# A change to a kernel

A Trainium2 kernel in raw Bass. Each change is traced through the code before it is run; then its result is given, and at the end why.

## The inputs

The reference program's inputs, by name, type and shape:

~~~text
L0_attn_x: float32 [1, 2048, 128]
L0_attn_Wq: float32 [128, 1024]
L0_attn_bq: float32 [1024]
L0_attn_Wk: float32 [128, 1024]
L0_attn_bk: float32 [1024]
L0_attn_Wv: float32 [128, 1024]
L0_attn_bv: float32 [1024]
L0_attn_Wo: float32 [1024, 128]
L0_attn_bo: float32 [128]
L0_ffn_gate_w: float32 [128, 8]
L0_ffn_w1: float32 [8, 128, 512]
L0_ffn_b1: float32 [8, 512]
L0_ffn_w2: float32 [8, 512, 128]
L0_ffn_b2: float32 [8, 128]
~~~

## The kernel

This version passes the check below. Parts that the changes do not touch are left out, as marked.

~~~python
import math
from contextlib import ExitStack
import numpy as np
import concourse.bass as bass
from concourse import mybir
ALU = mybir.AluOpType
ACT = mybir.ActivationFunctionType
F32 = mybir.dt.float32
F32R = mybir.dt.float32r
U32 = mybir.dt.uint32
P = 128
T, D = 2048, 128
H, DH = 16, 64
HD = H * DH
E, F = 8, 512
EPS = 1e-5
DEN_MIN = 1e-6
NC = T // P
SC = 4
NS = NC // SC
ST = SC * P
NP = H // 2
VW = DH + 1
CS = 2 * VW
GH = 4
NG = H // GH
FB = F // P
EJ = 2
QK_JOBS = 2 * NP
KN_JOBS = 2 * SC
# ... lines 31 to 36 stand in the diff
    with ExitStack() as ctx:
        def sb(name, shape, dt=F32):
            return ctx.enter_context(nc.sbuf_tensor(name, shape, dt))
        def sem(name):
            return ctx.enter_context(nc.semaphore(name))
        ps = ctx.enter_context(nc.psum_tensor("ps", [P, 8, 512], F32))
        x_sb = sb("x_sb", [P, NC, D])
        w_hi = [sb(f"w_hi{k}", [P, HD], F32R) for k in range(3)]
        w_lo = [sb(f"w_lo{k}", [P, HD], F32R) for k in range(3)]
        wo_sb = sb("wo_sb", [P, NP, D])
        gate_sb = sb("gate_sb", [P, E])
        gate_hi = sb("gate_hi", [P, E], F32R)
        gate_lo = sb("gate_lo", [P, E], F32R)
        brows = sb("brows", [2 * NP + E * FB, P])
        bcols = sb("bcols", [P, 2 * NP + E * FB])
        bv_all = sb("bv_all", [P, HD])
        bo_all = sb("bo_all", [P, D])
        b2_sb = sb("b2_sb", [E, D])
        rot = sb("rot", [P, 2, NC])
        mask = sb("mask", [P, 2 * P])
        ident = sb("ident", [P, P])
        iota = sb("iota", [P, E])
        neg_half = sb("neg_half", [P, NC])
        mv = sb("mv", [P, NC, 2])
        st6 = sb("st6", [P, NC, 6])
        rstd = sb("rstd", [P, NC])
        veps = sb("veps", [P, NC])
        xh = sb("xh", [P, SC, D])
        xT_hi = sb("xT_hi", [P, ST], F32R)
        xT_lo = sb("xT_lo", [P, ST], F32R)
        qT = sb("qT", [P, NP, ST])
        kT = sb("kT", [P, NP, ST])
        kn = sb("kn", [P, SC, HD])
        w_in = [kn[:, k, :] for k in range(3)]
        vb = sb("vb", [P, 2, HD // 2])
        vcs = sb("vcs", [P, SC, H, 2, VW])
        cs4 = sb("cs4", [P, 2, SC])
        am = sb("am", [P, 2, 2, 2 * P])
        state = sb("state", [P, NP, CS])
        tc = sb("tc", [P, 2, 2, GH // 2, VW])
        tcs = sb("tcs", [P, 2, H, VW])
        rden = sb("rden", [P, 2, H])
        dmax = sb("dmax", [P, 2, H])
        on = sb("on", [P, 2, H, DH])
        oT = sb("oT", [P, 2, NP, P])
        x2 = sb("x2", [P, SC, D])
# ... lines 83 to 86 left out
        yh = sb("yh", [P, SC, D])
        yT_hi = sb("yT_hi", [P, ST], F32R)
        yT_lo = sb("yT_lo", [P, ST], F32R)
        yTall = sb("yTall", [P, 2, T], F32R)
        lg = sb("lg", [P, SC, E])
        top = sb("top", [P, SC, E])
        idx = sb("idx", [P, SC, E], U32)
        idxf = sb("idxf", [P, SC, 2])
        holder = sb("holder", [P, 1])
        gap = sb("gap", [P, SC])
        th = sb("th", [P, SC])
        wts = sb("wts", [P, 2, SC])
        hot = sb("hot", [P, SC, E])
        comb = sb("comb", [P, SC, E])
        comb_all = sb("comb_all", [P, NC, E])
        combT = sb("combT", [E, SC, P])
        w1_in = sb("w1_in", [P, EJ, F])
        w1_hi = w_hi[0][:].rearrange("p (j f) -> p j f", j=EJ)
        w1_lo = w_lo[0][:].rearrange("p (j f) -> p j f", j=EJ)
        b1_now = sb("b1_now", [P, EJ * FB])
        w2_sb = sb("w2_sb", [P, EJ, FB, D])
        hT = qT[:].rearrange("p (a b) t -> p a b t", a=2)
        acc = x_sb
        x_in = [sem(f"x_in{k}") for k in range(NS)]
        c_in = sem("c_in")
        wl_in = [sem(f"wl_in{k}") for k in range(3)]
        brow_in = sem("brow_in")
        memsets = sem("memsets")
        bT_ps = sem("bT_ps")
        bT_ok = sem("bT_ok")
        whi_ok = sem("whi_ok")
# ... lines 118 to 124 stand in the diff
        xTlo_ok = sem("xTlo_ok")
        big_ps = sem("big_ps")
        big_ok = sem("big_ok")
        v_ps = sem("v_ps")
        v_add = sem("v_add")
        v_cos = sem("v_cos")
        v_sin = sem("v_sin")
        cs_ok = sem("cs_ok")
        vone = sem("vone")
        sc_ps = sem("sc_ps")
        am_ok = sem("am_ok")
        o_ps = sem("o_ps")
        tc_ok = sem("tc_ok")
        tcs_ok = sem("tcs_ok")
        st_ok = sem("st_ok")
        rden_ok = sem("rden_ok")
        on_ok = sem("on_ok")
        oT_ps = sem("oT_ps")
        oT_ok = sem("oT_ok")
        wo_ps = sem("wo_ps")
        x2_ok = sem("x2_ok")
        var2 = sem("var2")
        rstd2_ok = sem("rstd2_ok")
        yh_ok = sem("yh_ok")
        yT_ps = sem("yT_ps")
        yThi_ok = sem("yThi_ok")
        yTlo_ok = sem("yTlo_ok")
        yT_all = sem("yT_all")
        lg_ps = sem("lg_ps")
        gap_ok = sem("gap_ok")
        th_ok = sem("th_ok")
        comb_ok = sem("comb_ok")
        cT_ps = sem("cT_ps")
        cT_ok = sem("cT_ok")
        b2_ps = sem("b2_ps")
        acc0_ok = sem("acc0_ok")
        w1_load = [sem(f"w1_load{j}") for j in range(EJ)]
        w2_load = [sem(f"w2_load{j}") for j in range(EJ)]
        w1hi_ok = sem("w1hi_ok")
        w1lo_ok = sem("w1lo_ok")
        b1_ok = sem("b1_ok")
        h_ps = sem("h_ps")
        h_ok = sem("h_ok")
        y_ps = sem("y_ps")
        y_ok = sem("y_ok")
        stored = sem("stored")
        block = ctx.enter_context(nc.Block())
        f32 = lambda ap: ap.bitcast(F32)
        @block.sync
# ... lines 174 to 181 stand in the diff
            sp.dma_start(wo_sb[:], Wo.rearrange("(b p) n -> p b n", p=P)).then_inc(c_in, 16)
            for j in range(EJ):
                sp.dma_start(w1_in[:, j, :], w1[j]).then_inc(w1_load[j], 16)
                sp.dma_start(w2_sb[:, j, :, :], w2[j].rearrange("(b p) d -> p b d", p=P)).then_inc(w2_load[j], 16)
            with sp.Fori(1, E // EJ) as i:
                for j in range(EJ):
                    sp.wait_ge(w1hi_ok, i * EJ + (j + 1 - EJ))
                    sp.wait_ge(w1lo_ok, i * EJ + (j + 1 - EJ))
                    sp.dma_start(w1_in[:, j, :], w1[bass.ds(i * EJ + j, 1), :, :].rearrange("e d f -> d (e f)")
                                 ).then_inc(w1_load[j], 16)
                    sp.wait_ge(y_ps, i * STEPS + (j + 1 - EJ) * NS)
                    sp.dma_start(w2_sb[:, j, :, :], w2[bass.ds(i * EJ + j, 1), :, :].rearrange("e (b p) d -> p (e b) d", p=P)
                                 ).then_inc(w2_load[j], 16)
            ov = out.rearrange("a (c p) d -> p (a c) d", p=P)
            for k in range(NS):
                sp.wait_ge(y_ok, E * NS - NS + k + 1)
                sp.dma_start(ov[:, k * SC:(k + 1) * SC, :], acc[:, k * SC:(k + 1) * SC, :]).then_inc(stored, 16)
            sp.wait_ge(stored, 16 * NS)
        @block.gpsimd
        def _(pool):
            pool.memset(neg_half[:], -0.5).then_inc(memsets, 1)
            pool.memset(state[:], 0.0).then_inc(memsets, 1)
            pool.wait_ge(memsets, 2)
            for k in range(NS):
# ... lines 206 to 225 stand in the diff
            act.dma_start(brows[NP:2 * NP, :], bk.rearrange("(r p) -> r p", p=P)).then_inc(brow_in, 16)
            act.dma_start(brows[2 * NP:, :], b1.rearrange("e (b p) -> (e b) p", p=P)).then_inc(brow_in, 16)
            act.dma_start(ident[:], c_ident).then_inc(brow_in, 16)
            act.dma_start(rot[:], c_rot.rearrange("p (a c) -> p a c", a=2)).then_inc(c_in, 16)
            act.dma_start(mask[:], c_mask).then_inc(c_in, 16)
            act.dma_start(bv_all[:], bv.rearrange("(a n) -> a n", a=1).broadcast_to([P, HD])).then_inc(c_in, 16)
            act.dma_start(bo_all[:], bo.rearrange("(a n) -> a n", a=1).broadcast_to([P, D])).then_inc(c_in, 16)
# ... lines 233 to 254 stand in the diff
                                   ACT.Copy).then_inc(big_ok, 1)
                    act.wait_ge(v_add, i * V_JOBS + m + 1)
                    if m == 0:
                        act.wait_ge(cs_ok, i + 1)
# ... lines 259 to 270 stand in the diff
                    if n >= 2:
                        act.wait_ge(tcs_ok, i * GROUPS + n - 1)
                    act.activation(tc[:, n % 2, :, :, :],
# ... lines 274 to 288 stand in the diff
                for j in range(EJ):
                    act.wait_ge(w1_load[j], i * 16 + 16)
                    act.activation(w1_hi[:, j, :], w1_in[:, j, :], ACT.Copy).then_inc(w1hi_ok, 1)
                for n in range(STEPS):
                    j = n // NS
                    if n >= 2:
                        act.wait_ge(y_ps, i * STEPS + n - 1)
                    for b in range(FB):
                        act.wait_ge(h_ps, (i * STEPS + n) * FB + b + 1)
                        bank = (n * FB + b) % 4
                        act.activation(hT[:, n % 2, b, :], ps[:, bank, :], ACT.Gelu,
                                       bias=b1_now[:, j * FB + b:j * FB + b + 1]).then_inc(h_ok, 1)
# ... lines 301 to 443 stand in the diff
                    dve.wait_ge(w1hi_ok, i * EJ + j + 1)
                    dve.tensor_tensor(w1_lo[:, j, :], w1_in[:, j, :], f32(w1_hi[:, j, :]), ALU.subtract
                                      ).then_inc(w1lo_ok, 1)
                for n in range(STEPS):
                    j, s = n // NS, n % NS
                    dve.wait_ge(y_ps, i * STEPS + n + 1)
                    for c in range(SC):
                        k = s * SC + c
                        last = dve.scalar_tensor_tensor(
                            out=acc[:, k, :], in0=ps[:, 6 + n % 2, c * D:(c + 1) * D],
                            scalar=comb_all[:, k, bass.ds(i * EJ + j, 1)], in1=acc[:, k, :],
                            op0=ALU.mult, op1=ALU.add)
                    last.then_inc(y_ok, 1)
# ... lines 457 to 488 stand in the diff
                        pe.wait_ge(v_add, i * V_JOBS + m - 1)
                    split3(ps[:, 4 + m % 2, :], (xT_hi, xT_lo), (w_hi[2], w_lo[2]),
                           lambda t: t[:, c * P:(c + 1) * P], lambda t: t[:, half * 512:half * 512 + 512]
                           ).then_inc(v_ps, 1)
                    j = QK_JOBS + m
                    pe.wait_ge(big_ok, i * BIG_JOBS + j - 3)
                    for q in range(4):
# ... lines 496 to 586 stand in the diff
                def hidden(n):
                    j, s = n // NS, n % NS
                    if s == 0:
                        pe.wait_ge(w1lo_ok, i * EJ + j + 1)
                        pe.wait_ge(w1hi_ok, i * EJ + j + 1)
                    for b in range(FB):
                        k = n * FB + b
                        if k >= 4:
                            pe.wait_ge(h_ok, i * STEPS * FB + k - 3)
                        split3(ps[:, k % 4, :], (w1_hi, w1_lo), (0, 1),
                               lambda t: t[:, j, b * P:(b + 1) * P], lambda t: yTall[:, t, s * ST:(s + 1) * ST]
                               ).then_inc(h_ps, 1)
                def down(n):
                    j = n // NS
                    pe.wait_ge(h_ok, (i * STEPS + n + 1) * FB)
                    if n % NS == 0:
                        pe.wait_ge(w2_load[j], i * 16 + 16)
                    if n >= 2:
                        pe.wait_ge(y_ok, i * STEPS + n - 1)
                    for c in range(SC):
                        for b in range(FB):
                            last = mm(ps[:, 6 + n % 2, c * D:(c + 1) * D], hT[:, n % 2, b, c * P:(c + 1) * P],
                                      w2_sb[:, j, b, :], start=(b == 0), stop=(b == FB - 1))
                    last.then_inc(y_ps, 1)
                for n in range(STEPS + 1):
# ... lines 612 to 618 left out
def shape_constants():
    angles = np.float32(math.pi / (2.0 * T)) * np.arange(T, dtype=np.float32)
    rot = np.stack([np.cos(angles), np.sin(angles)]).astype(np.float32)
    rot = np.ascontiguousarray(rot.reshape(2, NC, P).transpose(2, 0, 1).reshape(P, 2 * NC))
    mask = np.tile(np.triu(np.ones((P, P), np.float32)), (1, 2))
    iota = np.tile(np.arange(E, dtype=np.float32), (P, 1))
    return {"c_rot": rot, "c_mask": mask, "c_ident": np.eye(P, dtype=np.float32), "c_iota": iota}
def kernel(**inputs):
# ... lines 627 to 633 left out
    out = nc.dram_tensor("out", (1, T, D), F32, kind="ExternalOutput").ap()
# ... lines 635 to 637 left out
~~~

## The check

Each version is built for the chip and then run in the instruction-level simulator with its race detector on. The run must end, and the outputs must be finite and agree with the reference within bounds. A version can fail by a data race, a semaphore race, a deadlock, NaN or inf, wrong values, a read of memory that it has not written, or a refusal by the build. The simulator fills memory that was never written with NaN and refuses most reads of bytes that still belong to an earlier tile. The race detector takes semaphore waits and drains, with what follows from them, as order. Queue order serves between TensorE's matmuls and transposes, except in the row-tile case below; on another engine it does not order a compute instruction's write after an earlier compute instruction's read, whatever the distance. It also counts as data races, when nothing orders them, two engines on one PSUM bank and 32-partition quadrant, reads included; two matmuls from different row tiles of one tiling mode into one bank and quadrant; and two Pool instructions in which different Q7 cores both read or both write the same 16 partitions, the cores being counted from each operand's start partition. A wait on an engine's compute instruction covers its earlier compute instructions. Most reads of SBUF or PSUM bytes last written under another tensor's name are refused, padding included.

## Change 1, to the kernel above

~~~diff
--- before.py
+++ after.py
@@ -31,6 +31,7 @@
 BIG_JOBS = QK_JOBS + KN_JOBS
 V_JOBS = 2 * SC
 GROUPS = SC * NG
+YT_AT, TANH_AT = 11, 2
 STEPS = EJ * NS
 def moe_block(nc, x, Wq, bq, Wk, bk, Wv, bv, Wo, bo, gate_w, w1, b1, w2, b2,
               c_rot, c_mask, c_ident, c_iota, out):
@@ -118,7 +119,17 @@
         wlo_ok = sem("wlo_ok")
         var1 = sem("var1")
         rstd1_ok = sem("rstd1_ok")
-        dve_step = sem("dve_step")
+        bn1_ok = sem("bn1_ok")
+        mv1_ok = sem("mv1_ok")
+        x2_open = sem("x2_open")
+        dmax_ok = sem("dmax_ok")
+        bn2_ok = sem("bn2_ok")
+        mv2_ok = sem("mv2_ok")
+        lg_ok = sem("lg_ok")
+        top_ok = sem("top_ok")
+        idx_ok = sem("idx_ok")
+        wts_ok = sem("wts_ok")
+        hot_ok = sem("hot_ok")
         xh_ok = sem("xh_ok")
         xT_ps = sem("xT_ps")
         xThi_ok = sem("xThi_ok")
@@ -174,8 +185,8 @@
         def _(sp):
             xv = x.rearrange("a (c p) d -> p (a c) d", p=P)
             sp.dma_start(x_sb[:, 0:SC, :], xv[:, 0:SC, :]).then_inc(x_in[0], 16)
+            sp.dma_start(w_in[1], Wk).then_inc(wl_in[1], 16)
             sp.dma_start(w_in[0], Wq).then_inc(wl_in[0], 16)
-            sp.dma_start(w_in[1], Wk).then_inc(wl_in[1], 16)
             sp.dma_start(w_in[2], Wv).then_inc(wl_in[2], 16)
             for k in range(1, NS):
                 sp.dma_start(x_sb[:, k * SC:(k + 1) * SC, :], xv[:, k * SC:(k + 1) * SC, :]).then_inc(x_in[k], 16)
@@ -206,20 +217,29 @@
                 pool.wait_ge(var1, k + 1)
                 pool.tensor_tensor(rstd[:, k * SC:(k + 1) * SC], veps[:, k * SC:(k + 1) * SC],
                                    neg_half[:, 0:SC], ALU.pow).then_inc(rstd1_ok, 1)
-            with pool.Fori(0, NS) as i:
-                for c in range(SC):
-                    pool.wait_ge(rden_ok, i * SC + c + 1)
-                    if c >= 2:
-                        pool.wait_ge(oT_ps, i * 2 * SC + 2 * (c - 1))
-                    pool.tensor_tensor(on[:, c % 2, :, :], tcs[:, c % 2, :, 0:DH],
-                                       rden[:, c % 2, :, None].broadcast_to([P, H, DH]), ALU.mult
-                                       ).then_inc(on_ok, 1)
+            def normalise(i, c):
+                pool.wait_ge(rden_ok, i * SC + c + 1)
+                if c >= 2:
+                    pool.wait_ge(oT_ps, i * 2 * SC + 2 * (c - 1))
+                pool.tensor_tensor(on[:, c % 2, :, :], tcs[:, c % 2, :, 0:DH],
+                                   rden[:, c % 2, :, None].broadcast_to([P, H, DH]), ALU.mult
+                                   ).then_inc(on_ok, 1)
+            def tail(i):
                 pool.wait_ge(var2, i + 1)
                 pool.tensor_tensor(rstd2[:], veps2[:], neg_half[:, 0:SC], ALU.pow).then_inc(rstd2_ok, 1)
                 pool.wait_ge(yThi_ok, i + 1)
                 pool.tensor_copy(yTall[:, 0, bass.ds(i * ST, ST)], f32(yT_hi[:])).then_inc(yT_all, 1)
                 pool.wait_ge(yTlo_ok, i + 1)
                 pool.tensor_copy(yTall[:, 1, bass.ds(i * ST, ST)], f32(yT_lo[:])).then_inc(yT_all, 1)
+            for c in range(SC):
+                normalise(0, c)
+            with pool.Fori(1, NS) as i:
+                tail(i - 1)
+                for c in range(SC):
+                    if c < 2:
+                        pool.wait_ge(oT_ps, (i - 1) * 2 * SC + 2 * (c + SC - 1))
+                    normalise(i, c)
+            tail(NS - 1)
         @block.scalar
         def _(act):
             act.dma_start(brows[0:NP, :], bq.rearrange("(r p) -> r p", p=P)).then_inc(brow_in, 16)
@@ -233,22 +253,32 @@
             act.dma_start(gate_sb[:], gate_w).then_inc(c_in, 16)
             act.dma_start(b2_sb[:], b2).then_inc(c_in, 16)
             act.dma_start(iota[:], c_iota).then_inc(c_in, 16)
-            for k in range(3):
+            for k in (1, 0, 2):
                 act.wait_ge(wl_in[k], 16)
                 act.activation(w_hi[k][:], w_in[k], ACT.Copy).then_inc(whi_ok, 1)
-            act.wait_ge(bT_ps, 1)
-            act.activation(bcols[:], ps[:, 6, 0:2 * NP + E * FB], ACT.Copy).then_inc(bT_ok, 1)
+                if k == 1:
+                    act.wait_ge(bT_ps, 1)
+                    act.activation(bcols[:], ps[:, 6, 0:2 * NP + E * FB], ACT.Copy).then_inc(bT_ok, 1)
+                    act.wait_ge(xT_ps, 1)
+                    act.activation(xT_hi[:], ps[:, 4, :], ACT.Copy).then_inc(xThi_ok, 1)
             act.wait_ge(c_in, 16 * 8)
             act.activation(gate_hi[:], gate_sb[:], ACT.Copy).then_inc(whi_ok, 1)
             act.wait_ge(bT_ok, 1)
-            with act.Fori(0, NS) as i:
-                act.wait_ge(xT_ps, i + 1)
-                act.activation(xT_hi[:], ps[:, 7, :], ACT.Copy).then_inc(xThi_ok, 1)
+            def turn_out(i, c):
+                for half in range(2):
+                    act.wait_ge(oT_ps, i * 2 * SC + 2 * c + half + 1)
+                    act.activation(oT[:, c % 2, half * 4:half * 4 + 4, :],
+                                   ps[:, 6 + half, :].rearrange("p (a b) -> p a b", b=P), ACT.Copy
+                                   ).then_inc(oT_ok, 1)
+            def front(i, tail):
                 for j in range(QK_JOBS):
                     act.wait_ge(big_ps, i * BIG_JOBS + j + 1)
                     dst = (kT if j < NP else qT)[:, j % NP, :]
                     col = (NP if j < NP else 0) + j % NP
                     act.activation(dst, ps[:, j % 4, :], ACT.Relu, bias=bcols[:, col:col + 1]).then_inc(big_ok, 1)
+                    if tail and j == YT_AT:
+                        act.wait_ge(yT_ps, i)
+                        act.activation(yT_hi[:], ps[:, 6, :], ACT.Copy).then_inc(yThi_ok, 1)
                 for m in range(KN_JOBS):
                     act.wait_ge(big_ps, i * BIG_JOBS + QK_JOBS + m + 1)
                     act.activation(kn[:, m // 2, (m % 2) * 512:(m % 2) * 512 + 512], ps[:, (QK_JOBS + m) % 4, :],
@@ -259,12 +289,13 @@
                     act.activation(vcs[:, m // 2, (m % 2) * 8:(m % 2) * 8 + 8, 0, 0:DH],
                                    vb[:, m % 2, :].rearrange("p (h d) -> p h d", d=DH), ACT.Copy,
                                    scale=cs4[:, 0, m // 2:m // 2 + 1]).then_inc(v_cos, 1)
-                def turn_out(c):
-                    for half in range(2):
-                        act.wait_ge(oT_ps, i * 2 * SC + 2 * c + half + 1)
-                        act.activation(oT[:, c % 2, half * 4:half * 4 + 4, :],
-                                       ps[:, 6 + half, :].rearrange("p (a b) -> p a b", b=P), ACT.Copy
-                                       ).then_inc(oT_ok, 1)
+                    if tail and m == TANH_AT:
+                        act.wait_ge(gap_ok, i)
+                        act.activation(th[:], gap[:], ACT.Tanh, scale=0.5).then_inc(th_ok, 1)
+            def comb_turned(i):
+                act.wait_ge(cT_ps, i + 1)
+                act.activation(combT[:], ps[0:E, 7, :].rearrange("p (a b) -> p a b", b=P), ACT.Copy).then_inc(cT_ok, 1)
+            def attention(i, tail):
                 for n in range(GROUPS):
                     c, g = n // NG, n % NG
                     act.wait_ge(o_ps, i * GROUPS + n + 1)
@@ -274,15 +305,24 @@
                                    ps[:, 2 + 2 * (n % 2):4 + 2 * (n % 2), 0:2 * CS]
                                    .rearrange("p a (b s v) -> p a b s v", b=2, s=2)[:, :, :, 0, :],
                                    ACT.Copy, scale=cs4[:, 0, c:c + 1]).then_inc(tc_ok, 1)
+                    if tail and n == 0:
+                        comb_turned(i - 1)
                     if g == 2 and c >= 1:
-                        turn_out(c - 1)
-                turn_out(SC - 1)
-                act.wait_ge(yT_ps, i + 1)
-                act.activation(yT_hi[:], ps[:, 6, :], ACT.Copy).then_inc(yThi_ok, 1)
-                act.wait_ge(gap_ok, i + 1)
-                act.activation(th[:], gap[:], ACT.Tanh, scale=0.5).then_inc(th_ok, 1)
-                act.wait_ge(cT_ps, i + 1)
-                act.activation(combT[:], ps[0:E, 7, :].rearrange("p (a b) -> p a b", b=P), ACT.Copy).then_inc(cT_ok, 1)
+                        turn_out(i, c - 1)
+            front(0, False)
+            attention(0, False)
+            with act.Fori(1, NS) as i:
+                turn_out(i - 1, SC - 1)
+                act.wait_ge(xT_ps, i + 1)
+                act.activation(xT_hi[:], ps[:, 4, :], ACT.Copy).then_inc(xThi_ok, 1)
+                front(i, True)
+                attention(i, True)
+            turn_out(NS - 1, SC - 1)
+            act.wait_ge(yT_ps, NS)
+            act.activation(yT_hi[:], ps[:, 6, :], ACT.Copy).then_inc(yThi_ok, 1)
+            act.wait_ge(gap_ok, NS)
+            act.activation(th[:], gap[:], ACT.Tanh, scale=0.5).then_inc(th_ok, 1)
+            comb_turned(NS - 1)
             with act.Fori(0, E // EJ) as i:
                 act.activation(b1_now[:], bcols[:, bass.ds(i * EJ * FB + 2 * NP, EJ * FB)], ACT.Copy).then_inc(b1_ok, 1)
                 act.wait_ge(b1_ok, i + 1)
@@ -301,143 +341,195 @@
                 act.wait_ge(h_ok, i * STEPS * FB + STEPS * FB)
         @block.vector
         def _(dve):
-            steps = [0]
-            def link(ins):
-                steps[0] += 1
-                ins.then_inc(dve_step, 1)
-                dve.wait_ge(dve_step, steps[0])
-            for k in range(NS):
+            def norm1_stats(k):
                 dve.wait_ge(x_in[k], 16)
                 for c in range(k * SC, (k + 1) * SC):
                     last = dve.bn_stats(st6[:, c, :], x_sb[:, c, :])
-                link(last)
+                last.then_inc(bn1_ok, 1)
+                dve.wait_ge(bn1_ok, k + 1)
                 for c in range(k * SC, (k + 1) * SC):
                     last = dve.bn_aggr(mv[:, c, :], st6[:, c, :])
-                link(last)
+                last.then_inc(mv1_ok, 1)
+                dve.wait_ge(mv1_ok, k + 1)
                 dve.tensor_scalar(veps[:, k * SC:(k + 1) * SC], mv[:, k * SC:(k + 1) * SC, 1], EPS, None, ALU.add
                                   ).then_inc(var1, 1)
-                if k < 3:
-                    dve.wait_ge(whi_ok, k + 1)
-                    dve.tensor_tensor(w_lo[k][:], w_in[k], f32(w_hi[k][:]), ALU.subtract).then_inc(wlo_ok, 1)
-            dve.wait_ge(whi_ok, 4)
-            dve.tensor_tensor(gate_lo[:], gate_sb[:], f32(gate_hi[:]), ALU.subtract).then_inc(wlo_ok, 1)
-            dve.wait_ge(rstd1_ok, NS)
-            dve.wait_ge(memsets, 2)
-            base = steps[0]
-            per = 0
-            with dve.Fori(0, NS) as i:
-                inner = [0]
-                PER = 12
-                def chain(ins):
-                    inner[0] += 1
-                    ins.then_inc(dve_step, 1)
-                    dve.wait_ge(dve_step, i * PER + base + inner[0])
+            def normed(i):
                 for c in range(SC):
                     dve.tensor_scalar(xh[:, c, :], x_sb[:, bass.ds(i * SC + c, 1), :].rearrange("p a d -> p (a d)"),
                                       mv[:, bass.ds(i * SC + c, 1), 0], rstd[:, bass.ds(i * SC + c, 1)],
                                       ALU.subtract, ALU.mult).then_inc(xh_ok, 1)
+            def low_half(k, count):
+                dve.wait_ge(whi_ok, count)
+                dve.tensor_tensor(w_lo[k][:], w_in[k], f32(w_hi[k][:]), ALU.subtract).then_inc(wlo_ok, 1)
+            def angles(i):
                 dve.tensor_copy(cs4[:], rot[:, :, bass.ds(i * SC, SC)]).then_inc(cs_ok, 1)
-                dve.wait_ge(xT_ps, i + 1)
+            def x_low(i):
                 dve.wait_ge(xThi_ok, i + 1)
-                dve.tensor_tensor(xT_lo[:], ps[:, 7, :], f32(xT_hi[:]), ALU.subtract).then_inc(xTlo_ok, 1)
+                dve.tensor_tensor(xT_lo[:], ps[:, 4, :], f32(xT_hi[:]), ALU.subtract).then_inc(xTlo_ok, 1)
+            def ones_columns(i):
                 dve.wait_ge(cs_ok, i + 1)
                 for c in range(SC):
                     for s in range(2):
                         last = dve.tensor_copy(vcs[:, c, :, s, DH], cs4[:, s, c:c + 1].broadcast_to([P, H]))
                 last.then_inc(vone, 1)
-                for m in range(V_JOBS):
-                    dve.wait_ge(v_ps, i * V_JOBS + m + 1)
-                    if m >= 2:
-                        dve.wait_ge(v_cos, i * V_JOBS + m - 1)
-                        dve.wait_ge(v_sin, i * V_JOBS + m - 1)
-                    dve.tensor_tensor(vb[:, m % 2, :], ps[:, 4 + m % 2, :], bv_all[:, (m % 2) * 512:(m % 2) * 512 + 512],
-                                      ALU.add).then_inc(v_add, 1)
-                    dve.wait_ge(v_add, i * V_JOBS + m + 1)
-                    dve.tensor_scalar(vcs[:, m // 2, (m % 2) * 8:(m % 2) * 8 + 8, 1, 0:DH],
-                                      vb[:, m % 2, :].rearrange("p (h d) -> p h d", d=DH),
-                                      cs4[:, 1, m // 2:m // 2 + 1], None, ALU.mult).then_inc(v_sin, 1)
-                def masked(n):
-                    dve.wait_ge(sc_ps, i * GROUPS + n + 1)
-                    if n >= 2:
-                        dve.wait_ge(o_ps, i * GROUPS + n - 1)
-                    dve.tensor_tensor(am[:, n % 2, :, :], ps[:, 0:2, 0:2 * P],
-                                      mask[:, None, :].broadcast_to([P, 2, 2 * P]), ALU.mult).then_inc(am_ok, 1)
-                def taken(n):
-                    c, g = n // NG, n % NG
-                    ob = ps[:, 2 + 2 * (n % 2):4 + 2 * (n % 2), :]
-                    if g == 0 and c >= 2:
-                        dve.wait_ge(on_ok, i * SC + c - 1)
-                    dve.wait_ge(tc_ok, i * GROUPS + n + 1)
-                    dve.tensor_tensor(state[:, 2 * g:2 * g + 2, :], ob[:, :, 2 * CS:3 * CS],
-                                      state[:, 2 * g:2 * g + 2, :], ALU.add).then_inc(st_ok, 1)
-                    for r in range(2):
-                        last = dve.scalar_tensor_tensor(
-                            out=tcs[:, c % 2, g * GH + r:(g + 1) * GH:2, :],
-                            in0=ob[:, r, 0:2 * CS].rearrange("p (b s v) -> p b s v", b=2, s=2)[:, :, 1, :],
-                            scalar=cs4[:, 1, c:c + 1], in1=tc[:, n % 2, r, :, :],
-                            op0=ALU.mult, op1=ALU.add)
-                    last.then_inc(tcs_ok, 1)
-                    if g == NG - 1:
-                        dve.wait_ge(tcs_ok, i * GROUPS + n + 1)
-                        chain(dve.tensor_scalar(dmax[:, c % 2, :], tcs[:, c % 2, :, DH], DEN_MIN, None, ALU.max))
-                        dve.reciprocal(rden[:, c % 2, :], dmax[:, c % 2, :]).then_inc(rden_ok, 1)
-                def residual(c):
-                    dve.wait_ge(wo_ps, i * SC + c + 1)
-                    dve.tensor_tensor(x2[:, c, :], ps[:, 7, 0:D], x2[:, c, :], ALU.add).then_inc(x2_ok, 1)
-                chain(dve.tensor_tensor(x2[:], x_sb[:, bass.ds(i * SC, SC), :],
-                                        bo_all[:, None, :].broadcast_to([P, SC, D]), ALU.add))
-                for n in range(GROUPS + 1):
-                    if n < GROUPS:
-                        masked(n)
-                    if n >= 1:
-                        taken(n - 1)
-                    if n % NG == 3 and n >= NG:
-                        residual(n // NG - 1)
-                residual(SC - 1)
+            def values(i, m):
+                dve.wait_ge(v_ps, i * V_JOBS + m + 1)
+                if m >= 2:
+                    dve.wait_ge(v_cos, i * V_JOBS + m - 1)
+                    dve.wait_ge(v_sin, i * V_JOBS + m - 1)
+                dve.tensor_tensor(vb[:, m % 2, :], ps[:, 4 + m % 2, :], bv_all[:, (m % 2) * 512:(m % 2) * 512 + 512],
+                                  ALU.add).then_inc(v_add, 1)
+                dve.wait_ge(v_add, i * V_JOBS + m + 1)
+                dve.tensor_scalar(vcs[:, m // 2, (m % 2) * 8:(m % 2) * 8 + 8, 1, 0:DH],
+                                  vb[:, m % 2, :].rearrange("p (h d) -> p h d", d=DH),
+                                  cs4[:, 1, m // 2:m // 2 + 1], None, ALU.mult).then_inc(v_sin, 1)
+            def masked(i, n):
+                dve.wait_ge(sc_ps, i * GROUPS + n + 1)
+                if n >= 2:
+                    dve.wait_ge(o_ps, i * GROUPS + n - 1)
+                dve.tensor_tensor(am[:, n % 2, :, :], ps[:, 0:2, 0:2 * P],
+                                  mask[:, None, :].broadcast_to([P, 2, 2 * P]), ALU.mult).then_inc(am_ok, 1)
+            def taken(i, n):
+                c, g = n // NG, n % NG
+                ob = ps[:, 2 + 2 * (n % 2):4 + 2 * (n % 2), :]
+                if g == 0 and c >= 2:
+                    dve.wait_ge(on_ok, i * SC + c - 1)
+                dve.wait_ge(tc_ok, i * GROUPS + n + 1)
+                dve.tensor_tensor(state[:, 2 * g:2 * g + 2, :], ob[:, :, 2 * CS:3 * CS],
+                                  state[:, 2 * g:2 * g + 2, :], ALU.add).then_inc(st_ok, 1)
+                for r in range(2):
+                    last = dve.scalar_tensor_tensor(
+                        out=tcs[:, c % 2, g * GH + r:(g + 1) * GH:2, :],
+                        in0=ob[:, r, 0:2 * CS].rearrange("p (b s v) -> p b s v", b=2, s=2)[:, :, 1, :],
+                        scalar=cs4[:, 1, c:c + 1], in1=tc[:, n % 2, r, :, :],
+                        op0=ALU.mult, op1=ALU.add)
+                last.then_inc(tcs_ok, 1)
+                if g == NG - 1:
+                    dve.wait_ge(tcs_ok, i * GROUPS + n + 1)
+                    dve.tensor_scalar(dmax[:, c % 2, :], tcs[:, c % 2, :, DH], DEN_MIN, None, ALU.max
+                                      ).then_inc(dmax_ok, 1)
+                    dve.wait_ge(dmax_ok, i * SC + c + 1)
+                    dve.reciprocal(rden[:, c % 2, :], dmax[:, c % 2, :]).then_inc(rden_ok, 1)
+            def residual(i, c):
+                dve.wait_ge(wo_ps, i * SC + c + 1)
+                dve.tensor_tensor(x2[:, c, :], ps[:, 7, 0:D], x2[:, c, :], ALU.add).then_inc(x2_ok, 1)
+            def norm2(i):
+                residual(i, SC - 1)
                 dve.wait_ge(x2_ok, i * SC + SC)
+                dve.memset(holder[:], 0.0)
                 for c in range(SC):
                     last = dve.bn_stats(st62[:, c, :], x2[:, c, :])
-                chain(last)
+                last.then_inc(bn2_ok, 1)
+                dve.wait_ge(bn2_ok, i + 1)
                 dve.memset(holder[:], 0.0)
                 for c in range(SC):
                     last = dve.bn_aggr(mv2[:, c, :], st62[:, c, :])
-                chain(last)
+                last.then_inc(mv2_ok, 1)
+                dve.wait_ge(mv2_ok, i + 1)
                 dve.tensor_scalar(veps2[:], mv2[:, :, 1], EPS, None, ALU.add).then_inc(var2, 1)
+            def normed2(i):
                 dve.wait_ge(rstd2_ok, i + 1)
                 for c in range(SC):
                     last = dve.tensor_scalar(yh[:, c, :], x2[:, c, :], mv2[:, c, 0:1], rstd2[:, c:c + 1],
                                              ALU.subtract, ALU.mult)
                 last.then_inc(yh_ok, 1)
-                dve.wait_ge(yT_ps, i + 1)
+            def y_low(i):
                 dve.wait_ge(yThi_ok, i + 1)
                 dve.tensor_tensor(yT_lo[:], ps[:, 6, :], f32(yT_hi[:]), ALU.subtract).then_inc(yTlo_ok, 1)
+            def best_two(i):
                 dve.wait_ge(lg_ps, i + 1)
-                chain(dve.tensor_copy(lg[:], ps[:, 7, 0:SC * E].rearrange("p (c e) -> p c e", e=E)))
+                dve.tensor_copy(lg[:], ps[:, 7, 0:SC * E].rearrange("p (c e) -> p c e", e=E)).then_inc(lg_ok, 1)
+                dve.wait_ge(lg_ok, i + 1)
                 dve.memset(holder[:], 0.0)
                 for c in range(SC):
                     last = dve.max(top[:, c, :], lg[:, c, :])
-                chain(last)
+                last.then_inc(top_ok, 1)
+                dve.wait_ge(top_ok, i + 1)
                 dve.tensor_tensor(gap[:], top[:, :, 0], top[:, :, 1], ALU.subtract).then_inc(gap_ok, 1)
                 for c in range(SC):
                     last = dve.max_index(idx[:, c, :], top[:, c, :], lg[:, c, :])
-                chain(last)
+                last.then_inc(idx_ok, 1)
+                dve.wait_ge(idx_ok, i + 1)
                 dve.tensor_copy(idxf[:], idx[:, :, 0:2])
+            def combine(i):
                 dve.wait_ge(th_ok, i + 1)
                 dve.tensor_scalar(wts[:, 0, :], th[:], 0.5, 0.5, ALU.mult, ALU.add)
-                chain(dve.tensor_scalar(wts[:, 1, :], th[:], -0.5, 0.5, ALU.mult, ALU.add))
-                for c in range(SC):
-                    last = dve.tensor_scalar(hot[:, c, :], iota[:], idxf[:, c, 1:2], wts[:, 1, c:c + 1],
-                                             ALU.is_equal, ALU.mult)
+                dve.tensor_scalar(wts[:, 1, :], th[:], -0.5, 0.5, ALU.mult, ALU.add).then_inc(wts_ok, 1)
+                dve.wait_ge(wts_ok, i + 1)
+                for c in range(SC):
+                    dve.tensor_scalar(hot[:, c, :], iota[:], idxf[:, c, 1:2], wts[:, 1, c:c + 1],
+                                      ALU.is_equal, ALU.mult)
                     last = dve.tensor_scalar(comb[:, c, :], iota[:], idxf[:, c, 0:1], wts[:, 0, c:c + 1],
                                              ALU.is_equal, ALU.mult)
-                chain(last)
+                last.then_inc(hot_ok, 1)
+                dve.wait_ge(hot_ok, i + 1)
                 dve.tensor_tensor(comb[:], comb[:], hot[:], ALU.add).then_inc(comb_ok, 1)
                 dve.wait_ge(comb_ok, i + 1)
                 dve.tensor_copy(comb_all[:, bass.ds(i * SC, SC), :], comb[:])
+            def open_sum(i):
                 dve.wait_ge(b2_ps, i + 1)
                 dve.tensor_tensor(acc[:, bass.ds(i * SC, SC), :], ps[:, 6, :].rearrange("p (c d) -> p c d", d=D),
                                   x2[:], ALU.add).then_inc(acc0_ok, 1)
-                assert inner[0] == PER, inner[0]
+            def open_residual(i):
+                dve.tensor_tensor(x2[:], x_sb[:, bass.ds(i * SC, SC), :],
+                                  bo_all[:, None, :].broadcast_to([P, SC, D]), ALU.add).then_inc(x2_open, 1)
+            def attention(i, tail):
+                for n in range(GROUPS + 1):
+                    if n < GROUPS:
+                        masked(i, n)
+                    if n == 1:
+                        if tail:
+                            open_sum(i - 1)
+                            dve.wait_ge(acc0_ok, i)
+                        open_residual(i)
+                        if not tail:
+                            for k in range(1, NS):
+                                norm1_stats(k)
+                    if n >= 1:
+                        taken(i, n - 1)
+                    if n % NG == 3 and n >= NG:
+                        if n // NG == 1:
+                            dve.wait_ge(x2_open, i + 1)
+                        residual(i, n // NG - 1)
+            norm1_stats(0)
+            low_half(1, 1)
+            dve.wait_ge(rstd1_ok, 1)
+            normed(0)
+            low_half(0, 2)
+            x_low(0)
+            low_half(2, 3)
+            dve.wait_ge(whi_ok, 4)
+            dve.tensor_tensor(gate_lo[:], gate_sb[:], f32(gate_hi[:]), ALU.subtract).then_inc(wlo_ok, 1)
+            angles(0)
+            ones_columns(0)
+            for m in range(V_JOBS):
+                values(0, m)
+            dve.wait_ge(memsets, 2)
+            attention(0, False)
+            dve.wait_ge(rstd1_ok, NS)
+            with dve.Fori(1, NS) as i:
+                normed(i)
+                angles(i)
+                x_low(i)
+                norm2(i - 1)
+                ones_columns(i)
+                normed2(i - 1)
+                y_low(i - 1)
+                values(i, 0)
+                values(i, 1)
+                best_two(i - 1)
+                values(i, 2)
+                values(i, 3)
+                combine(i - 1)
+                for m in range(4, V_JOBS):
+                    values(i, m)
+                attention(i, True)
+            norm2(NS - 1)
+            normed2(NS - 1)
+            y_low(NS - 1)
+            best_two(NS - 1)
+            combine(NS - 1)
+            open_sum(NS - 1)
             dve.wait_ge(acc0_ok, NS)
             with dve.Fori(0, E // EJ) as i:
                 for j in range(EJ):
@@ -457,32 +549,39 @@
         @block.tensor
         def _(pe):
             mm = pe.matmul
-            pe.wait_ge(brow_in, 16 * 4)
-            pe.transpose(ps[:, 6, 0:2 * NP + E * FB], brows[:], ident[0:2 * NP + E * FB, 0:2 * NP + E * FB]
-                         ).then_inc(bT_ps, 1)
-            pe.wait_ge(bT_ok, 1)
-            pe.wait_ge(c_in, 16 * 8)
             def split3(o, a, b, part_a, part_b):
                 mm(o, part_a(a[0]), part_b(b[0]), start=True, stop=False)
                 mm(o, part_a(a[0]), part_b(b[1]), start=False, stop=False)
                 return mm(o, part_a(a[1]), part_b(b[0]), start=False, stop=True)
-            with pe.Fori(0, NS) as i:
+            def turn_x(i):
                 for c in range(SC):
                     pe.wait_ge(xh_ok, i * SC + c + 1)
-                    last = pe.transpose(ps[:, 7, c * P:(c + 1) * P], xh[:, c, :], ident[:])
+                    last = pe.transpose(ps[:, 4, c * P:(c + 1) * P], xh[:, c, :], ident[:])
                 last.then_inc(xT_ps, 1)
+            def front(i, tail):
                 pe.wait_ge(xThi_ok, i + 1)
                 pe.wait_ge(xTlo_ok, i + 1)
                 for j in range(QK_JOBS):
                     w = 1 if j < NP else 0
-                    if j == 0:
-                        pe.wait_ge(whi_ok, 4)
-                        pe.wait_ge(wlo_ok, 4)
+                    if not tail and j == 0:
+                        pe.wait_ge(bT_ok, 1)
+                    if not tail and j % NP == 0:
+                        pe.wait_ge(whi_ok, 1 + j // NP)
+                        pe.wait_ge(wlo_ok, 1 + j // NP)
                     if j >= 4:
                         pe.wait_ge(big_ok, i * BIG_JOBS + j - 3)
                     b = j % NP
                     split3(ps[:, j % 4, :], (w_hi[w], w_lo[w]), (xT_hi, xT_lo),
                            lambda t: t[:, b * P:(b + 1) * P], lambda t: t[:]).then_inc(big_ps, 1)
+                    if tail and j == 2:
+                        project(i - 1, SC - 1)
+                    if tail and j == YT_AT:
+                        turn_y(i - 1)
+                if tail:
+                    gate(i - 1)
+                else:
+                    pe.wait_ge(whi_ok, 4)
+                    pe.wait_ge(wlo_ok, 4)
                 for m in range(V_JOBS):
                     c, half = m // 2, m % 2
                     if m >= 2:
@@ -496,91 +595,118 @@
                         last = pe.transpose(ps[:, j % 4, q * P:(q + 1) * P],
                                             kT[:, half * 4 + q, c * P:(c + 1) * P], ident[:])
                     last.then_inc(big_ps, 1)
+                    if tail and m == V_JOBS - 1:
+                        turn_comb(i - 1)
                 pe.wait_ge(big_ok, i * BIG_JOBS + BIG_JOBS)
                 pe.wait_ge(v_add, i * V_JOBS + V_JOBS)
-                def scores(n):
-                    c, g = n // NG, n % NG
-                    if n >= 1:
-                        pe.wait_ge(am_ok, i * GROUPS + n)
-                    for h in range(g * GH, (g + 1) * GH):
-                        r = slice(64 * (h % 2), 64 * (h % 2) + 64)
-                        col = (h % GH) // 2 * P
-                        last = mm(ps[:, h % 2, col:col + P], kT[r, h // 2, c * P:(c + 1) * P],
-                                  qT[r, h // 2, c * P:(c + 1) * P], start=True, stop=True)
-                    last.then_inc(sc_ps, 1)
-                def outputs(n):
-                    c, g = n // NG, n % NG
-                    pe.wait_ge(am_ok, i * GROUPS + n + 1)
-                    if n >= 2:
-                        pe.wait_ge(tcs_ok, i * GROUPS + n - 1)
-                        pe.wait_ge(st_ok, i * GROUPS + n - 1)
-                    if c >= 1:
-                        pe.wait_ge(st_ok, i * GROUPS + n - NG + 1)
-                    if g == 0:
-                        pe.wait_ge(v_cos, i * V_JOBS + 2 * c + 2)
-                        pe.wait_ge(v_sin, i * V_JOBS + 2 * c + 2)
-                        pe.wait_ge(vone, i + 1)
-                    for h in range(g * GH, (g + 1) * GH):
-                        q, r = h % GH // 2, h % 2
-                        mm(ps[:, 2 + 2 * (n % 2) + r, q * CS:(q + 1) * CS], am[:, n % 2, r, q * P:(q + 1) * P],
-                           vcs[:, c, h, :, :].rearrange("p s v -> p (s v)"), start=(q == 0), stop=False,
-                           skip_group_check=True)
-                    for h in range(g * GH, (g + 1) * GH):
-                        q, r = h % GH // 2, h % 2
-                        rows = slice(64 * r, 64 * r + 64)
-                        mm(ps[:, 2 + 2 * (n % 2) + r, q * CS:(q + 1) * CS], qT[rows, h // 2, c * P:(c + 1) * P],
-                           state[rows, h // 2, :], start=False, stop=True, skip_group_check=True)
-                    for h in range(g * GH, (g + 1) * GH):
-                        q, r = h % GH // 2, h % 2
-                        last = mm(ps[64 * r:64 * r + 64, 2 + 2 * (n % 2) + q, 2 * CS:3 * CS],
-                                  kn[:, c, h * DH:(h + 1) * DH], vcs[:, c, h, :, :].rearrange("p s v -> p (s v)"),
-                                  start=True, stop=True, skip_group_check=True)
-                    last.then_inc(o_ps, 1)
-                def turn_out(c):
-                    pe.wait_ge(on_ok, i * SC + c + 1)
-                    for half in range(2):
-                        if half == 1 and c >= 1:
-                            pe.wait_ge(x2_ok, i * SC + c)
-                        for q in range(4):
-                            pr = half * 4 + q
-                            last = pe.transpose(ps[:, 6 + half, q * P:(q + 1) * P],
-                                                on[:, c % 2, 2 * pr:2 * pr + 2, :].rearrange("p h d -> p (h d)"),
-                                                ident[:])
-                        last.then_inc(oT_ps, 1)
-                def project(c):
-                    pe.wait_ge(oT_ok, i * 2 * SC + 2 * c + 2)
-                    for pr in range(NP):
-                        last = mm(ps[:, 7, 0:D], oT[:, c % 2, pr, :], wo_sb[:, pr, :], start=(pr == 0), stop=(pr == NP - 1))
-                    last.then_inc(wo_ps, 1)
-                for n in range(GROUPS + 1):
-                    if n < GROUPS:
-                        scores(n)
-                    if n >= 1:
-                        outputs(n - 1)
-                    if n % NG == 2 and n >= NG:
-                        turn_out(n // NG - 1)
-                    if n % NG == 3 and n >= NG:
-                        project(n // NG - 1)
-                turn_out(SC - 1)
-                project(SC - 1)
+            def scores(i, n):
+                if n == 0:
+                    pe.wait_ge(c_in, 16 * 8)
+                c, g = n // NG, n % NG
+                if n >= 1:
+                    pe.wait_ge(am_ok, i * GROUPS + n)
+                for h in range(g * GH, (g + 1) * GH):
+                    r = slice(64 * (h % 2), 64 * (h % 2) + 64)
+                    col = (h % GH) // 2 * P
+                    last = mm(ps[:, h % 2, col:col + P], kT[r, h // 2, c * P:(c + 1) * P],
+                              qT[r, h // 2, c * P:(c + 1) * P], start=True, stop=True)
+                last.then_inc(sc_ps, 1)
+            def outputs(i, n):
+                c, g = n // NG, n % NG
+                pe.wait_ge(am_ok, i * GROUPS + n + 1)
+                if n >= 2:
+                    pe.wait_ge(tcs_ok, i * GROUPS + n - 1)
+                    pe.wait_ge(st_ok, i * GROUPS + n - 1)
+                if c >= 1:
+                    pe.wait_ge(st_ok, i * GROUPS + n - NG + 1)
+                if g == 0:
+                    pe.wait_ge(v_cos, i * V_JOBS + 2 * c + 2)
+                    pe.wait_ge(v_sin, i * V_JOBS + 2 * c + 2)
+                    pe.wait_ge(vone, i + 1)
+                vh = lambda h: vcs[:, c, h, :, :].rearrange("p s v -> p (s v)")
+                for h in range(g * GH, (g + 1) * GH):
+                    q, r = h % GH // 2, h % 2
+                    mm(ps[:, 2 + 2 * (n % 2) + r, q * CS:(q + 1) * CS], am[:, n % 2, r, q * P:(q + 1) * P],
+                       vh(h), start=(q == 0), stop=False, skip_group_check=True)
+                for h in range(g * GH, (g + 1) * GH):
+                    q, r = h % GH // 2, h % 2
+                    rows = slice(64 * r, 64 * r + 64)
+                    mm(ps[:, 2 + 2 * (n % 2) + r, q * CS:(q + 1) * CS], qT[rows, h // 2, c * P:(c + 1) * P],
+                       state[rows, h // 2, :], start=False, stop=True, skip_group_check=True)
+                for h in range(g * GH, (g + 1) * GH):
+                    q, r = h % GH // 2, h % 2
+                    last = mm(ps[64 * r:64 * r + 64, 2 + 2 * (n % 2) + q, 2 * CS:3 * CS],
+                              kn[:, c, h * DH:(h + 1) * DH], vh(h), start=True, stop=True, skip_group_check=True)
+                last.then_inc(o_ps, 1)
+            def turn_out(i, c):
+                pe.wait_ge(on_ok, i * SC + c + 1)
+                for half in range(2):
+                    if half == 1 and c >= 1:
+                        pe.wait_ge(x2_ok, i * SC + c)
+                    for q in range(4):
+                        pr = half * 4 + q
+                        last = pe.transpose(ps[:, 6 + half, q * P:(q + 1) * P],
+                                            on[:, c % 2, 2 * pr:2 * pr + 2, :].rearrange("p h d -> p (h d)"),
+                                            ident[:])
+                    last.then_inc(oT_ps, 1)
+            def project(i, c):
+                pe.wait_ge(oT_ok, i * 2 * SC + 2 * c + 2)
+                for pr in range(NP):
+                    last = mm(ps[:, 7, 0:D], oT[:, c % 2, pr, :], wo_sb[:, pr, :], start=(pr == 0), stop=(pr == NP - 1))
+                last.then_inc(wo_ps, 1)
+            def turn_y(i):
                 pe.wait_ge(yh_ok, i + 1)
                 for c in range(SC):
                     last = pe.transpose(ps[:, 6, c * P:(c + 1) * P], yh[:, c, :], ident[:])
                 last.then_inc(yT_ps, 1)
+            def gate(i):
                 pe.wait_ge(yThi_ok, i + 1)
                 pe.wait_ge(yTlo_ok, i + 1)
                 for c in range(SC):
                     last = split3(ps[:, 7, c * E:(c + 1) * E], (yT_hi, yT_lo), (gate_hi, gate_lo),
                                   lambda t: t[:, c * P:(c + 1) * P], lambda t: t[:])
                 last.then_inc(lg_ps, 1)
+            def turn_comb(i):
                 pe.wait_ge(comb_ok, i + 1)
                 for c in range(SC):
                     last = pe.transpose(ps[0:E, 7, c * P:(c + 1) * P], comb[:, c, :], ident[:])
                 last.then_inc(cT_ps, 1)
+            def biases(i):
                 pe.wait_ge(cT_ok, i + 1)
                 for c in range(SC):
                     last = mm(ps[:, 6, c * D:(c + 1) * D], combT[:, c, :], b2_sb[:], start=True, stop=True)
                 last.then_inc(b2_ps, 1)
+            def attention(i, tail):
+                for n in range(GROUPS + 1):
+                    if n < GROUPS:
+                        scores(i, n)
+                    if n >= 1:
+                        outputs(i, n - 1)
+                    if tail and n == 1:
+                        biases(i - 1)
+                    if n % NG == 2 and n >= NG:
+                        if n // NG == 1 and tail:
+                            pe.wait_ge(acc0_ok, i)
+                        turn_out(i, n // NG - 1)
+                    if n % NG == 3 and n >= NG:
+                        project(i, n // NG - 1)
+            pe.wait_ge(brow_in, 16 * 4)
+            pe.transpose(ps[:, 6, 0:2 * NP + E * FB], brows[:], ident[0:2 * NP + E * FB, 0:2 * NP + E * FB]
+                         ).then_inc(bT_ps, 1)
+            turn_x(0)
+            front(0, False)
+            attention(0, False)
+            with pe.Fori(1, NS) as i:
+                turn_x(i)
+                turn_out(i - 1, SC - 1)
+                front(i, True)
+                attention(i, True)
+            turn_out(NS - 1, SC - 1)
+            project(NS - 1, SC - 1)
+            turn_y(NS - 1)
+            gate(NS - 1)
+            turn_comb(NS - 1)
+            biases(NS - 1)
             pe.wait_ge(acc0_ok, NS)
             pe.wait_ge(yT_all, 2 * NS)
             with pe.Fori(0, E // EJ) as i:
~~~

### Trace

1. The hunks in order:
 - Constants `YT_AT, TANH_AT = 11, 2`.
 - `dve_step` splits into eleven semaphores.
 - SP loads Wk before Wq.
 - Pool delays `tail` (rstd2, yTall) by one trip, behind `Fori(1, NS)`.
 - ACT casts w_hi in order 1, 0, 2; takes xT_hi from bank 4 instead of 7; takes yT_hi after QK job 11, tanh after m=2, combT after group 0.
 - DVE is split into functions. Chunk i-1's norm2, gating and opening sum are interleaved with chunk i; `norm1_stats(1..3)` moves into `attention(0)`.
 - PE moves c_in to scores, waits per weight, and interleaves project, turn_y, gate, turn_comb and biases. Banks 4, 6 and 7 change hands.

2. Start-up: can it deadlock? ACT casts w_hi[1] (whi_ok 1), then waits bT_ps 1 and xT_ps 1. PE needs brow_in 64 for the bias transpose, then xh_ok 1..4. DVE runs `norm1_stats(0)`, `low_half(1, 1)`, rstd1_ok 1 and `normed(0)`. None needs anything later than whi_ok 1, so ACT continues to w_hi[0] (2), w_hi[2] (3) and gate (4). DVE's wlo_ok counts follow: w_lo[1], w_lo[0], w_lo[2], gate. PE's `1 + j // NP` asks 1 at j=0 with w=1, and 2 at j=8 with w=0. The counts match their weights.

3. What did the old early c_in wait protect? Eight DMAs feed it: Wo, rot, mask, bv, bo, gate, b2, iota. ident is on brow_in, which PE waits. DVE reads rot only after whi_ok 4, and ACT's gate cast waited 128 first. PE's first wo_sb and b2_sb reads follow scores' wait. kn aliases w_in: ACT's first kn write follows a PE job after `pe.wait_ge(wlo_ok, 4)`, so DVE has read every w_in.

4. Bank 4 on trip i: groups with n odd use banks 4 and 5, and n=15 ends chunk i-1. Could `turn_x(i)` overwrite it under its readers? PE waits xh_ok; `normed(i)` stands after `taken(i-1, 15)` on DVE, and that group waited tcs_ok 16 and, before it, ACT's tc_ok. A wait on a later DVE instruction covers the earlier reads. This also covers group 14 in banks 2 and 3 before QK jobs 2 and 3. ACT reads bank 4, DVE after xThi_ok, PE reuses it after xTlo_ok. The dropped xT_ps wait on DVE is implied by xThi_ok.

5. Trip i=1, hand-run of the turn from chunk 0:
 - DVE `normed(1)`, angles, then x_low waiting xThi_ok 2.
 - ACT first does `turn_out(0, 3)`, needing oT_ps 8. PE issues that after turn_x(1), with on_ok 4 and x2_ok 3, both produced by attention(0).
 - ACT then casts xT_hi; DVE x_low; PE front, project at j=2 with oT_ok 8; DVE residual on wo_ps 4.
 - norm2 gives var2 1, Pool `tail(0)` gives rstd2, yh_ok 1 reaches PE at j=11.
 - ACT takes yT_hi after big_ps for j=11, already issued. DVE y_low, then gate after j=15.
 
 Nothing cycles.

6. V jobs: DVE does values 0 and 1, best_two, values 2 and 3, combine. PE gate precedes m=0, so lg_ps is met. ACT's tanh after m=2 needs gap_ok, which precedes values 2. combine needs th_ok 1; values 3 needs only v_cos 2 of that trip. PE's m=6 waits v_add 5, behind combine; turn_comb at m=7 finds comb_ok. Again no loop.

7. Attention n=1 with tail: DVE does masked(1), then waits b2_ps. PE does scores(1), outputs(0), biases on cT_ok; ACT does tc 0, then combT. biases needs no taken(0), so it proceeds. `turn_out(i, 0)` at n=6 waits acc0_ok i before reusing bank 6.

8. Bank 7 in turn: turn_out half 1 (ACT; oT_ok before project), project (DVE residual; yh_ok before gate), gate (DVE lg; comb_ok before turn_comb), combT (ACT; cT_ok before the next turn_out). Bank 6: turn_out half 0, yT (gate waits yThi and yTlo), biases, then acc0_ok. Every handover has a wait.

9. Buffers that lost end-of-trip ordering:
 - `on` for c<2: Pool waits oT_ps at (i-1)*8+6 and +8, the right older slots.
 - tcs for c<2 has no on_ok wait. Is Pool's read of `normalise(i-1, 2)` and `normalise(i-1, 3)` ordered? DVE's norm2(i-1) waits wo_ps, PE's project follows turn_out's on_ok (i-1)*4+4: closed.
 - yT_hi read by Pool tail(i-2): later normalise(i-1) increments on_ok, leading through oT_ps to ACT. yT_lo inherits it via yThi_ok.
 - yh, mv2, rstd2: turn_y's and normed2's reads are covered by yThi_ok, then var2 for Pool.
 - x2: open_sum reads, `acc0_ok, i` is waited, then open_residual; first residual waits x2_open i+1 at n=7.
 - x_sb chunk i-1 is overwritten by open_sum after x2_open was waited.

10. DVE's own dependencies: queue order gives no write after read. cs4's last reads precede the tcs_ok wait at g=3; idxf is covered by wts_ok; idx and top by later waits; dmax by on_ok through Pool for c≥2, and by the PE chain for c<2. Each holder memset is followed by a wait. comb's next write follows b2_ps, thus PE's read. comb_all is covered by acc0_ok before the expert loop.

11. The last trip and drain: PE does turn_out(3,3), project, turn_y, gate, turn_comb, biases; ACT, DVE and Pool drain in matching order. Counts end at yT_ps 4, acc0_ok 4, yT_all 8. ACT overwrites w_hi[0] after cT_ps 4, past all QK matmuls. PE's banks 0–3, 6 and 7 are free by acc0_ok 4 and cT_ok 4.

12. Operands keep their engines and shapes; no tensor is added. st62, mv2 and veps2 declarations are in omitted lines and unchanged. Semaphores grow by ten.

13. Weighing: no fault was found. The riskiest access is `turn_x(i)` writing bank 4 just after group 15; `pe.wait_ge(xh_ok, i * SC + c + 1)` closes it. The expectation is a pass, with residual doubt about a missed same-engine hazard.

Verdict before the run: it passes the check (chance of passing: 87 in 100).

### Result

The version passed the check.

## Why change 1 passed

A near version failed with a data race:

~~~text
RaceCondition: Single-core race (core 0)
READ(ident) without proper synchronization with prior op WRITE(ident) that updates brow_in to 64, but this READ only waited on brow_in >= 0. The prior op is SDMA packets on HWDGE queue of Activation (qActDynamicHW) engines 0,1,2,3,4,5,6,7,8,9,10,11,12,13,14,15 (#3 on engine 0).
Prior Instruction I-207 : ACT DMACopy out=[dt.float32@ident_set:[[128, 128], [1, 128]]] in=[dt.float32@c_ident_set:[[128, 128], [1, 128]]] queue=qActDynamicHW mode=Copy oob_is_err=True cce_op=AluOpType.bypass single_packet=False ant_dge_precooked=True  update:S[brow_in]+=16
[cut]
~~~

From that version to this one:

~~~diff
--- before.py
+++ after.py
@@ -564,4 +564,6 @@
                 for j in range(QK_JOBS):
                     w = 1 if j < NP else 0
+                    if not tail and j == 0:
+                        pe.wait_ge(bT_ok, 1)
                     if not tail and j % NP == 0:
                         pe.wait_ge(whi_ok, 1 + j // NP)
@@ -599,4 +601,6 @@
                 pe.wait_ge(v_add, i * V_JOBS + V_JOBS)
             def scores(i, n):
+                if n == 0:
+                    pe.wait_ge(c_in, 16 * 8)
                 c, g = n // NG, n % NG
                 if n >= 1:
@@ -687,8 +691,8 @@
                     if n % NG == 3 and n >= NG:
                         project(i, n // NG - 1)
-            turn_x(0)
             pe.wait_ge(brow_in, 16 * 4)
             pe.transpose(ps[:, 6, 0:2 * NP + E * FB], brows[:], ident[0:2 * NP + E * FB, 0:2 * NP + E * FB]
                          ).then_inc(bT_ps, 1)
+            turn_x(0)
             front(0, False)
             attention(0, False)
~~~

The easiest break is at start-up. The change drops PE's early `pe.wait_ge(c_in, 16 * 8)` and `pe.wait_ge(bT_ok, 1)`, and `turn_x(0)` waits only `pe.wait_ge(xh_ok, i * SC + c + 1)`. That wait covers `xh` but not `ident`, the transpose's other operand. `act.dma_start(ident[:], c_ident)` is one of four DMAs on `brow_in`.

ACT issues that DMA before its `whi_ok` casts, but issue is not completion: the Trainium skill's DMA page says only the full increment shows that the data has landed. With four DMAs on one semaphore, only 64 proves all of them.

The passing version places `pe.wait_ge(brow_in, 16 * 4)` and the bias transpose before `turn_x(0)`, so every later PE read of `ident` is ordered. The kernel before the change had the same wait at the head of the PE block.

In the near version `turn_x(0)` stood first. Its message names a READ of `ident` that "only waited on brow_in >= 0" against a write that brings `brow_in` to 64. The reader is not named; likely it is the first transpose of `turn_x(0)`.

Elsewhere the handovers hold: `xh_ok` follows `taken(i - 1, 15)` on DVE, which frees bank 4 before `turn_x(i)`.

On a chip. No chip run of this version is shown, and a pass in the simulator leaves that open.

The trace in hindsight. Step 3 decided it, with "ident is on brow_in, which PE waits", joined to step 2's "PE needs brow_in 64 for the bias transpose"; neither says that this wait must stand ahead of `turn_x(0)`, the order the near version broke. Step 5 has one false phrase: "on_ok 4 and x2_ok 3, both produced by attention(0)". Pool's `normalise(0, c)` increments `on_ok`; only `x2_ok` 3 comes from DVE's attention, at n = 7, 11 and 15. Step 13 ranks bank 4 as riskiest; the near run shows `ident`. The pass settles for the simulator the doubt about "a missed same-engine hazard". Step 12 rests on left-out lines for `st62`, `mv2` and `veps2`.

To carry over. When instructions are moved ahead of a wait at the start of an engine's block, list every operand they read, constants such as `ident` included, and find for each a wait or an explicit drain that covers its write and precedes the first read: for `ident` here, the full count of `brow_in`.
